# A change to a kernel

A Trainium2 kernel in raw Bass for eight cores. Each change is traced through the code before it is run; then its result is given, and at the end why.

## The inputs

From the reference program:

~~~python
kernel_name = 'mk_cond_seq_d1_seqx_r2_7b0f0c'
~~~

The reference program's inputs, by name, type and shape, before any split over the cores:

~~~text
x: float32 [2, 2048, 512]
cond_1024: float32 [2, 512]
L0_cond_ln1_w: float32 [512]
L0_cond_ln1_b: float32 [512]
L0_cond_ln2_w: float32 [512]
L0_cond_ln2_b: float32 [512]
L0_cond_ada_w: float32 [512, 3072]
L0_cond_ada_b: float32 [3072]
L0_cond_qkv_w: float32 [512, 1536]
L0_cond_qkv_b: float32 [1536]
L0_cond_proj_w: float32 [512, 512]
L0_cond_proj_b: float32 [512]
L0_cond_fc1_w: float32 [512, 2048]
L0_cond_fc1_b: float32 [2048]
L0_cond_fc2_w: float32 [2048, 512]
L0_cond_fc2_b: float32 [512]
~~~

## The kernel

This version passes the check below. Parts that the changes do not touch are left out, as marked.

~~~python
from contextlib import ExitStack
import numpy as np
import concourse.bass as bass
from concourse import mybir
F32 = mybir.dt.float32
F32R = mybir.dt.float32r
ALU = mybir.AluOpType
ACT = mybir.ActivationFunctionType
AX_X = mybir.AxisListType.X
NCORES = 8
P = 128
B, L, D = 2, 2048, 512
H, HD = 16, 32
FF = 4 * D
LN_EPS = 1e-5
KT = D // P
FT = FF // P
PER_ROW = NCORES // B
CH = L // PER_ROW
NCH = L // CH
TT = CH // P
HG = P // HD
NG = H // HG
NKT = L // P
SCALE = 1.0 / float(np.sqrt(np.float32(HD)))
NADA = 6
STACK = 3 * HD
C_COND, C_LN1W, C_LN1B, C_LN2W, C_LN2B = 0, 4, 8, 12, 16
C_ADAB = 20
C_QKVB = C_ADAB + NADA * KT
C_FC1B = C_QKVB + 3 * KT
N_COLS = C_FC1B + FT
OUT = []
# ... lines 34 to 42 left out
U = {item: u for u, item in enumerate(OUT)}
FIRST = [U[("k", c, 0)] for c in range(NCH)] + [len(OUT)]
KQ = [item for item in OUT if item[0] in "kq"]
NBANK = 3
NST = 3
MXQ = HG * TT
MX = MXQ * NCH
AHEAD = 8
TURN_AT = NKT - 2
MX_COUNTS = (HG,) * TURN_AT + (2, AHEAD - 2)
RING = 4
LAG = 2
PAIRS, QUADS = NKT // 2, NKT // 4
LAST = NG - 1
EARLY = 4
def split_terms(a_hi, a_lo, b_hi, b_lo):
    return ((a_hi, b_hi), (a_hi, b_lo), (a_lo, b_hi))
def max_use(s, k):
    return (MX + 1) * s + k
def turn_use(s):
    return (MX + 1) * s + MX
MX_INSIDE = ((0,) * 9 + (2, 3, 3), (1,) * 9 + (3,) * 3, (1,) * 9 + (3,) * 3, (2, 2, 0, 0, 5, 5, 6, 8))
def maxima_in_phase1(u):
    counts = [n for chunk in MX_INSIDE for n in chunk]
    at = sum(counts[:u])
    return [(m // MX, m % MX) for m in range(at, at + counts[u])]
HEADS = range(HG)
DVE_ADDS = {5: [("quad", 0, 0)], 7: [("quad", 0, 1)], 8: [("quad", 0, 2)], 9: [("quad", 0, 3)]}
QUADS_BY_POOL = (1,)
RUNNING = 6
DVE_ADDS_LAST = {6: [("running", 1, j) for j in HEADS], 8: [("running", 2, j) for j in HEADS],
                 9: [("pair", 3, j) for j in HEADS] + [("running", 3, j) for j in HEADS], 11: [("running", 4, j) for j in HEADS],
                 12: [("running", 5, j) for j in HEADS], 15: [("pair", 7, j) for j in HEADS]}
def dve_adds(s):
    return DVE_ADDS_LAST if s == LAST else DVE_ADDS
def maxima_in_step(s, kt):
    if kt < TURN_AT:
        return [(s + 1, k) for k in range(AHEAD + sum(MX_COUNTS[:kt]), AHEAD + sum(MX_COUNTS[:kt + 1]))] if s + 1 < NG else []
    return [(s + 2, k) for k in range(sum(MX_COUNTS[TURN_AT:kt]), sum(MX_COUNTS[TURN_AT:kt + 1]))] if s + 2 < NG else []
def tile_at(pos):
    return pos - 1
def on_dve(s, what, which):
    return any((what, which, 0) in adds for adds in dve_adds(s).values())
def by_dve(s, p):
    return on_dve(s, "pair", p)
def quad_engine(s, q):
    if on_dve(s, "quad", q):
        return "dve"
    return "pool" if s < LAST and q in QUADS_BY_POOL else None
def sum_units(s):
    if s == LAST:
        return [(0, True), (RUNNING, False), (RUNNING + 1, True)]
    units = []
    for q in range(QUADS):
        if quad_engine(s, q):
            units.append((2 * q, True))
        else:
            units += [(2 * q, False), (2 * q + 1, True)]
    return units
SUMS_AT = {0: 10, 2: 12, 4: 15, 5: NKT + 1, 6: NKT + 1, 7: NKT + 2}
SUMS_AT_LAST = {0: NKT, 6: NKT, 7: NKT}
DEN_AT, RECIP_AT, NORM_AT = 3, 6, 10
def pair_slot(s, p):
    return p % 4 if s < LAST or p == 0 else 1 + (p - 1) % 3
def all_summed(s):
    return sum(ends for a in range(s + 1) for _, ends in sum_units(a))
def sums_at(s, p):
    return (SUMS_AT_LAST if s == LAST else SUMS_AT)[p]
def overlay(nc, ctx, name, *layouts):
    made, size = {}, 0
    for layout in layouts:
        with ExitStack() as trial:
            for n, shape, dt in layout:
                made[n] = trial.enter_context(nc.sbuf_tensor(n, shape, dt))
        size = max(size, sum(int(np.prod(shape[1:])) for _, shape, _ in layout))
    ctx.enter_context(nc.sbuf_tensor(f"{name}_space", [P, size], F32))
    return made
def build(nc, ins, out):
    with ExitStack() as ctx:
        def sb(name, shape, dt=F32):
            return ctx.enter_context(nc.sbuf_tensor(name, shape, dt))
        def sem(name):
            return ctx.enter_context(nc.semaphore(name))
        k_dram = nc.dram_tensor("k_dram", [NG, 2, P, L], F32)
        q_dram = nc.dram_tensor("q_dram", [NG, 2, P, CH], F32)
        rec_dram = nc.dram_tensor("rec_dram", [HG, CH], F32)
        ident = sb("ident", [P, P])
        pick4 = sb("pick4", [P, P])
        ones = sb("ones", [P, HD])
# ... lines 132 to 145 left out
        W = [P, KT, D]
# ... lines 147 to 183 left out
        prob, pair = [r[f"prob{n}"] for n in range(RING)], [r[f"pair{n}"] for n in range(4)]
# ... lines 185 to 191 left out
        bank = [ctx.enter_context(nc.psum_tensor(f"bank{n}", [P, CH], F32)) for n in range(8)]
# ... lines 193 to 195 left out
        o_ps, den_ps = bank[6], bank[7]
# ... lines 197 to 214 left out
        zeroed, pick_zeroed, consts_set, ident_done, ones_set = sem("zeroed"), sem("pick_zeroed"), sem("consts_set"), sem("ident_done"), sem("ones_set")
# ... lines 216 to 220 left out
        stats_done, mv_done, eps_done, rstd_done = sem("stats_done"), sem("mv_done"), sem("eps_done"), sem("rstd_done")
        xn_done, turned, h32_done, hT_hi_done, hT_done = sem("xn_done"), sem("turned"), sem("h32_done"), sem("hT_hi_done"), sem("hT_done")
        out_full, hi_done = sem("out_full"), sem("hi_done")
        out_free = [sem(f"out_free{n}") for n in range(NBANK)]
        mx_full, mx_free, m16_done, mrow_done = sem("mx_full"), sem("mx_free"), sem("m16_done"), sem("mrow_done")
        s_full, exp_done, values_done, sums_done = sem("s_full"), sem("exp_done"), sem("values_done"), sem("sums_done")
        pool_pairs, dve_pairs, pool_quads, dve_quads, running_sums = sem("pool_pairs"), sem("dve_pairs"), sem("pool_quads"), sem("dve_quads"), sem("running_sums")
        o_copied, den_copied, rec_done, norm_done = sem("o_copied"), sem("den_copied"), sem("rec_done"), sem("norm_done")
        den_spread, rec_stored, rec_loaded, den_turned, rec_spread, rec_turned = sem("den_spread"), sem("rec_stored"), sem("rec_loaded"), sem("den_turned"), sem("rec_spread"), sem("rec_turned")
        wp_gated, wp_hi_done, wp_lo_done, res_biased = sem("wp_gated"), sem("wp_hi_done"), sem("wp_lo_done"), sem("res_biased")
        w1_hi_done, w1_lo_done = sem("w1_hi_done"), sem("w1_lo_done")
        w2_gated, w2_hi_done, w2_lo_done = sem("w2_gated"), sem("w2_hi_done"), sem("w2_lo_done")
        a_hi_done, a_hi_tiles, a_lo_done = sem("a_hi_done"), sem("a_hi_tiles"), sem("a_lo_done")
# ... lines 234 to 236 left out
        def freed(u):
            return out_free[u % NBANK], u // NBANK + 1
        def stored(n):
            kind, c, g = KQ[n]
            return (k_stored[g], 16 * (c + 1)) if kind == "k" else (q_stored[g], 16)
        def score_bank(n):
            m = n - HG * NKT * LAST
            return ring_ps[n % NBANK] if m < 0 else (ring_ps + mx_ps)[m % (2 * NBANK)]
        def f_bank(f):
            return bank[f - 2] if 2 <= f < EARLY else f_ps[f % 2]
        def last_in_bank(f):
            return f - EARLY if f < EARLY + 2 else f - 2
        def turn_bank(n):
            return tr_first[n] if n < TT else tr_ps[n % 2]
        def pair_added(s, p, j):
            mine = by_dve(s, p)
            before = sum(by_dve(a, b) == mine for a in range(NG) for b in range(PAIRS) if (a, b) < (s, p))
            return (dve_pairs if mine else pool_pairs), HG * before + j + 1
        def quad_added(s, q, j):
            by = quad_engine(s, q)
            before = sum(quad_engine(a, b) == by for a in range(NG) for b in range(QUADS) if (a, b) < (s, q))
            return (dve_quads if by == "dve" else pool_quads), HG * before + j + 1
        def running_added(p, j):
            return HG * (p - 1) + j + 1
        def add_pair(engine, s, p, j):
            n = PAIRS * s + p
            if s == LAST and p >= 4:
                engine.wait_ge(running_sums, running_added(p - 3, j))
            elif j == 0 and n >= 4:
                engine.wait_ge(sums_done, (n - 4) // 2 + 1)
            engine.wait_ge(exp_done, HG * (NKT * s + 2 * p + 1) + j + 1)
            engine.tensor_tensor(pair[pair_slot(s, p)][:, j, :], prob[2 * p % RING][:, j, :], prob[(2 * p + 1) % RING][:, j, :],
                                 ALU.add).then_inc(dve_pairs if by_dve(s, p) else pool_pairs, 1)
        def add_quad(engine, s, q, j):
            engine.wait_ge(*pair_added(s, 2 * q, j))
            engine.wait_ge(*pair_added(s, 2 * q + 1, j))
            even, odd = pair[2 * q % 4], pair[(2 * q + 1) % 4]
            engine.tensor_tensor(even[:, j, :], even[:, j, :], odd[:, j, :], ALU.add).then_inc(
                dve_quads if quad_engine(s, q) == "dve" else pool_quads, 1)
        def add_running(engine, s, p, j):
            if p == 1:
                engine.wait_ge(*pair_added(s, 0, j))
            else:
                engine.wait_ge(running_sums, running_added(p - 1, j))
            engine.wait_ge(*pair_added(s, p, j))
            engine.tensor_tensor(pair[0][:, j, :], pair[0][:, j, :], pair[pair_slot(s, p)][:, j, :], ALU.add).then_inc(running_sums, 1)
        x_v = ins["x"].rearrange("(t p) d -> p t d", p=P)
        out_v = out.rearrange("(t p) d -> p t d", p=P)
        block = ctx.enter_context(nc.Block())
        @block.sync
        def _(sp):
            def load_x(h):
                if h >= 2:
                    sp.wait_ge(xn_done, 2 * h - 2)
                sp.dma_start(x_in[h % 2][:, :, :], x_v[:, 2 * h:2 * h + 2, :]).then_inc(x_loaded[h % 2], 16)
            def load_ada(n):
                sp.dma_start(ada[n][:, :, :], ins["ada_w"][n].rearrange("(k p) n -> p k n", p=P)).then_inc(ada_loaded[n], 16)
            def load_wk(n):
                half = slice(2 * n, 2 * n + 2)
                sp.dma_start(w_raw[0][:, half, :], ins["qkv_w"].rearrange("(k p) n -> p k n", p=P)[:, half, D:2 * D]).then_inc(wk_loaded[n], 16)
            def stage_out(n, u):
                kind, c, g = KQ[n]
                sp.wait_ge(*freed(u))
                dst = k_dram[g, :, :, c * CH:(c + 1) * CH] if kind == "k" else q_dram[g, :, :, :]
                sp.dma_start(dst.rearrange("s p t -> p s t"), st[n % NST][:, :, :].bitcast(F32)).then_inc(stored(n)[0], 16)
            def load_k(g, c):
                sp.wait_ge(k_stored[g], 16 * (c + 1))
                for at, half in enumerate((0, 0, 1)):
                    sp.dma_start(ks[g % 2][at * HD:(at + 1) * HD, :, c * CH:(c + 1) * CH].bitcast(F32),
                                 k_dram[g, half, :, c * CH:(c + 1) * CH].rearrange("(j p) t -> p j t", p=HD)).then_inc(k_loaded[g][c], 16)
            def load_q(g):
                sp.wait_ge(q_stored[g], 16)
                for at, half in enumerate((0, 1, 0)):
                    sp.dma_start(qs[g % 3][at * HD:(at + 1) * HD, :, :].bitcast(F32),
                                 q_dram[g, half].rearrange("(j p) t -> p j t", p=HD)).then_inc(q_loaded[g], 16)
            def store_max(s):
                sp.wait_ge(mrow_done, s + 1)
                sp.dma_start(qs[s % 3][STACK:STACK + 1, :, :].bitcast(F32).rearrange("o j (q p) -> o (j q) p", p=P),
                             mrow[:, :].bitcast(F32)).then_inc(m_loaded[s], 16)
            def invert(s):
                sp.wait_ge(den_copied, s + 1)
                sp.dma_start(den_flat[:, :], rec[0:P:HD, :].rearrange("j (r q) -> j r q", r=HD)).then_inc(den_spread, 16)
                sp.wait_ge(rec_done, s + 1)
                sp.dma_start(rec_dram[:, :].rearrange("j (r q) -> (j r) q", r=HD), rec_flat[:, :]).then_inc(rec_stored, 16)
                sp.wait_ge(rec_stored, 16 * (s + 1))
                sp.dma_start(rec[:, :], rec_dram[:, None, :].to_broadcast([HG, HD, CH])).then_inc(rec_loaded, 16)
            sp.dma_start(cols[:, :], ins["cols"]).then_inc(cols_loaded, 16)
            load_x(0)
# ... lines 325 to 383 left out
            def load_w1(n):
                sp.dma_start(w1_raw[n][:, :, :], ins["fc1_w"].rearrange("(k p) n -> p k n", p=P)[:, :, n * D:(n + 1) * D]).then_inc(w1_loaded[n], 16)
            def load_w2(n):
                sp.dma_start(w2_raw[n][:, :, :], ins["fc2_w"].rearrange("(f p) n -> p f n", p=P)[:, 4 * n:4 * n + 4, :]).then_inc(w2_loaded[n], 16)
            load_w1(0)
            invert(2)
            sp.wait_ge(s_full, HG * NKT * NG)
            load_w2(0)
            sp.wait_ge(values_done, NKT * NG)
            sp.wait_ge(pool_pairs, pair_added(LAST, PAIRS - 2, HG - 1)[1])
            sp.wait_ge(dve_pairs, pair_added(LAST, PAIRS - 1, HG - 1)[1])
            for n in range(1, 4):
                load_w1(n)
                load_w2(n)
                if n == 1:
                    sp.wait_ge(norm_done, LAST + TT)
                    sp.dma_start(b2_bc[:, :], ins["fc2_b"][None, :].to_broadcast([P, D])).then_inc(b2_loaded, 16)
# ... lines 401 to 405 left out
        def _(pool):
# ... lines 407 to 409 left out
            nc.gpsimd.affine_select(out=ident[:, :], in_=ident[:, :], compare_op=ALU.not_equal, fill=1.0, base=0,
                                    pattern=[[-1, P]], channel_multiplier=1).then_inc(ident_done, 1)
            nc.gpsimd.memset(ones[:, :], 1.0).then_inc(consts_set, 1)
            def rstds(n, slot):
                pool.wait_ge(eps_done, n + 1)
                nc.gpsimd.tensor_tensor(rstd[:, slot:slot + 1], var_eps[:, slot:slot + 1], minus_half[:, :], ALU.pow).then_inc(rstd_done, 1)
# ... lines 416 to 423 left out
            nc.gpsimd.memset(ks[0][STACK:STACK + 1, :, :].bitcast(F32), 1.0).then_inc(ones_set, 1)
            pool.wait_ge(ones_set, 1)
            for n in range(TT, NKT):
                rstds(n, n % TT)
            for s in range(NG):
                for p in range(PAIRS):
                    if not by_dve(s, p):
                        for j in range(HG):
                            add_pair(pool, s, p, j)
                    if p % 2 == 1 and quad_engine(s, p // 2) == "pool":
                        for j in range(HG):
                            add_quad(pool, s, p // 2, j)
            def gate_w2(n):
                pool.wait_ge(w2_loaded[n], 16)
                nc.gpsimd.tensor_tensor(w2_raw[n][:, :, :], w2_raw[n][:, :, :], gates[:, 1:2, :].to_broadcast([P, 4, D]), ALU.mult).then_inc(w2_gated, 1)
# ... lines 439 to 447 left out
            for k in range(TT):
                pool.wait_ge(xm_done, k + 1)
                nc.gpsimd.tensor_tensor(xres[:, k, :], xres[:, k, :], b2_bc[:, :], ALU.add).then_inc(x1_biased, 1)
        @block.tensor
        def _(pe):
            def partials(dst, n, sem_):
                pe.wait_ge(ada_loaded[n], 16)
                for k in range(KT):
                    last = nc.tensor.matmul(dst[k * HD:(k + 1) * HD, :], silu_rep[:, k, :], ada[n][:, k, :], start=True, stop=True)
                last.then_inc(sem_, 1)
            def columns(dst, n, sem_):
                for m in range(KT):
                    last = nc.tensor.matmul(dst[:, m:m + 1], part[:, n % 2, m * P:(m + 1) * P], pick4[:, 0:1], start=True, stop=True)
                last.then_inc(sem_, 1)
            def transposes(n):
                pe.wait_ge(xn_done, n + 1)
                if n >= TT:
                    pe.wait_ge(h32_done, n - 1)
                for j in range(KT):
                    last = nc.tensor.transpose(turn_bank(n)[:, j, :], xn[n % 2][:, j * P:(j + 1) * P], ident[:, :])
                last.then_inc(turned, 1)
            def maximum(s, k):
                c, j, q = k // MXQ, k // TT % HG, k % TT
                if k == 0:
                    pe.wait_ge(q_loaded[s], 48)
                if j == 0 and q == 0:
                    pe.wait_ge(k_loaded[s][c], 48)
                n = max_use(s, k)
                if n >= NBANK:
                    pe.wait_ge(mx_free, n - NBANK + 1)
                nc.tensor.matmul(mx_ps[n % NBANK][:, :], qs[s % 3][0:STACK, j, q * P:(q + 1) * P],
                                 ks[s % 2][0:STACK, j, c * CH:(c + 1) * CH], start=True, stop=True).then_inc(mx_full, 1)
            def turn_max(s):
                n = turn_use(s)
                pe.wait_ge(m16_done, s + 1)
                pe.wait_ge(mx_free, n - NBANK + 1)
                nc.tensor.transpose(mx_ps[n % NBANK][0:MXQ, 0:P], m16[:, :], ident[:, :]).then_inc(mx_full, 1)
# ... lines 485 to 539 left out
            def first_outputs(u, half):
                pe.wait_ge(hT_done, 2 * half + 2)
                tok, f = slice(half * CH // 2, (half + 1) * CH // 2), slice(u * P, (u + 1) * P)
                for k in range(KT):
                    if half == 0 and u == 0 and k % 2 == 0:
                        pe.wait_ge(wk_lo_done, k // 2 + 1)
                    for n, (lhs, rhs) in enumerate(split_terms(w_hi[0][:, k, f], w_lo[0][:, k, f], hT_hi[0][:, k, tok], hT_lo[0][:, k, tok])):
                        last = nc.tensor.matmul(ring_ps[u][:, tok], lhs, rhs, start=(k == 0 and n == 0), stop=(k == KT - 1 and n == 2))
                if half == 1:
                    last.then_inc(out_full, 1)
# ... lines 550 to 562 left out
            def score(s, kt, j):
                n = HG * (NKT * s + kt) + j
                m = n - HG * NKT * LAST
                if m >= 2 * NBANK:
                    pe.wait_ge(exp_done, n - 2 * NBANK + 1)
                elif m >= NBANK:
                    pe.wait_ge(mx_free, turn_use(LAST) + 1)
# ... lines 570 to 573 left out
                else:
                    pe.wait_ge(exp_done, n - NBANK + 1)
                nc.tensor.matmul(score_bank(n)[:, :], ks[s % 2][:, j, kt * P:(kt + 1) * P], qs[s % 3][:, j, :],
                                 start=True, stop=True).then_inc(s_full, 1)
            def values(s, kt):
                if kt == 0 and s >= 1:
                    pe.wait_ge(o_copied, s)
                pe.wait_ge(exp_done, HG * (NKT * s + kt + 1))
                for j in range(HG):
                    f = slice(s * P + j * HD, s * P + (j + 1) * HD)
                    last = nc.tensor.matmul(o_ps[j * HD:(j + 1) * HD, :], vs[:, kt, f], prob[kt % RING][:, j, :],
                                            start=(kt == 0), stop=(kt == NKT - 1))
                last.then_inc(values_done, 1)
            def key_sums(s, p, ends):
                if p == 0 and s >= 1:
                    pe.wait_ge(den_copied, s)
                if s == LAST and p == 0:
                    pe.wait_ge(running_sums, running_added(RUNNING - 1, HG - 1))
                else:
                    pe.wait_ge(*(quad_added(s, p // 2, HG - 1) if quad_engine(s, p // 2) else pair_added(s, p, HG - 1)))
                for j in range(HG):
                    last = nc.tensor.matmul(den_ps[j * HD:(j + 1) * HD, :], ones[:, :], pair[pair_slot(s, p)][:, j, :],
                                            start=(p == 0), stop=((p, ends) == sum_units(s)[-1]))
                if ends:
                    last.then_inc(sums_done, 1)
            def proj(k, g):
                tok = slice(k * P, (k + 1) * P)
                for n, (lhs, rhs) in enumerate(split_terms(a_hi[:, g, tok], a_lo[:, g, tok], wp_hi[:, g, :], wp_lo[:, g, :])):
                    last = nc.tensor.matmul(proj_ps[k][:, :], lhs, rhs, start=(g == 0 and n == 0), stop=(g == LAST and n == 2))
                return last
            for s in range(NG):
                pe.wait_ge(m_loaded[s], 16)
# ... lines 606 to 610 left out
                for kt in range(NKT):
                    todo = maxima_in_step(s, kt)
                    turning = s + 1 < NG and kt == TURN_AT
                    for j in range(HG):
                        score(s, kt, j)
                        if turning and j == 2:
                            turn_max(s + 1)
                        if not turning or j == HG - 1:
                            for m in todo[len(todo) * j // HG:len(todo) * (j + 1) // HG] if not turning else todo:
                                maximum(*m)
                        if j == 0:
                            if kt >= LAG:
                                values(s, kt - LAG)
                            elif s >= 1:
                                values(s - 1, NKT - LAG + kt)
                    for p, ends in sum_units(s):
                        if sums_at(s, p) == kt:
                            key_sums(s, p, ends)
                    if s >= 1:
                        for p, ends in sum_units(s - 1):
                            if sums_at(s - 1, p) == NKT + kt:
                                key_sums(s - 1, p, ends)
            def turn_den():
                pe.wait_ge(den_copied, NG)
                for q in range(TT):
                    last = nc.tensor.transpose(den_turn[:, q, :], rec[:, q * P:(q + 1) * P], ident[:, :])
                last.then_inc(den_turned, 1)
            def turn_rec():
                pe.wait_ge(rec_spread, 1)
                for q in range(TT):
                    last = nc.tensor.transpose(rec_ps[:, q * P:(q + 1) * P], rec[:, q * P:(q + 1) * P], ident[:, :])
                last.then_inc(rec_turned, 1)
            def proj_last(k):
                pe.wait_ge(a_lo_done, LAST + k + 1)
                proj(k, LAST).then_inc(proj_full, 1)
            def turn_m(k):
                pe.wait_ge(xm_done, k + 1)
                if k == 0:
                    pe.wait_ge(o_copied, NG)
                if k >= 2:
                    pe.wait_ge(h32m_done, k - 1)
                for j in range(KT):
                    last = nc.tensor.transpose(tr_ps[k % 2][:, j, :], xm[k % 2][:, j * P:(j + 1) * P], ident[:, :])
                last.then_inc(xm_turned, 1)
            values(LAST, NKT - 2)
            values(LAST, NKT - 1)
            for p, ends in sum_units(LAST):
                if sums_at(LAST, p) >= NKT:
                    key_sums(LAST, p, ends)
            def fc1(f, half=None):
                if half is None:
                    if f % 4 == 0:
                        pe.wait_ge(w1_lo_done, f // 4 + 1)
                    pe.wait_ge(g32_done, last_in_bank(f) + 1)
                    tok = slice(0, CH)
                else:
                    tok = slice(half * CH // 2, (half + 1) * CH // 2)
                n, at = f // 4, slice(f % 4 * P, (f % 4 + 1) * P)
                for k in range(KT):
                    for m, (lhs, rhs) in enumerate(split_terms(w1_hi[n][:, k, at], w1_lo[n][:, k, at], h2_hi[:, k, tok], h2_lo[:, k, tok])):
                        last = nc.tensor.matmul(f_bank(f)[:, tok], lhs, rhs, start=(k == 0 and m == 0), stop=(k == KT - 1 and m == 2))
                if half != 0:
                    last.then_inc(f_full, 1)
# ... lines 674 to 688 left out
            def early_fc1(f):
                if f == 0:
                    pe.wait_ge(w1_lo_done, 1)
                    pe.wait_ge(norm_done, LAST + TT)
                    pe.wait_ge(h2_done, 2)
                if f >= 2:
                    pe.wait_ge(x1_done, f - 1)
                fc1(f, 0)
# ... lines 697 to 733 left out
        def _(act):
            def modulate(n):
                act.wait_ge(mod_done, 2)
                act.wait_ge(turned, n + 1)
                if n >= 2:
                    act.wait_ge(hT_done, n - 1)
                for j in range(KT):
                    last = nc.scalar.activation(h32[n % 2][:, j, :], turn_bank(n)[:, j, :], ACT.Identity,
                                                bias=mod_b[:, 0, j:j + 1], scale=mod_w[:, 0, j:j + 1])
                last.then_inc(h32_done, 1)
            act.wait_ge(cols_loaded, 16)
            nc.scalar.activation(expc[:, :], cols[:, C_COND:C_COND + KT], ACT.Exp, scale=-1.0).then_inc(expc_done, 1)
            for n in range(2):
                act.wait_ge(part_full, n + 1)
                nc.scalar.activation(part[:, n, :], mx_ps[n][:, :], ACT.Copy).then_inc(part_done, 1)
            def upper(n):
                act.wait_ge(w_loaded[n], 16)
                nc.scalar.activation(w_hi[n][:, :, :], w_raw[n][:, :, :], ACT.Copy).then_inc(w_hi_done, 1)
            def upper_k(n):
                act.wait_ge(wk_loaded[n], 16)
                nc.scalar.activation(w_hi[0][:, 2 * n:2 * n + 2, :], w_raw[0][:, 2 * n:2 * n + 2, :], ACT.Copy).then_inc(wk_hi_done[n], 1)
            upper_k(0)
# ... lines 756 to 762 left out
            for u, (kind, c, i) in enumerate(OUT):
                src = ring_ps[u % NBANK]
                if kind in "kq":
                    n = KQ.index((kind, c, i))
                    act.wait_ge(out_full, u + 1)
                    if n >= NST:
                        act.wait_ge(*stored(n - NST))
                    at = C_QKVB + (KT if kind == "k" else 0) + i
                    nc.scalar.activation(st[n % NST][:, 0, :], src[:, :], ACT.Identity, bias=cols[:, at:at + 1]).then_inc(hi_done, 1)
                elif kind == "v":
                    act.wait_ge(out_full, u + 1)
                    nc.scalar.activation(vs[:, TT * c + i, :], src[:, :], ACT.Copy).then_inc(out_free[u % NBANK], 1)
                elif kind == "part":
                    act.wait_ge(out_full, u + 1)
                    nc.scalar.activation(part[:, i % 2, :], src[:, :], ACT.Copy).then_inc(out_free[u % NBANK], 1)
                pos = u - FIRST[c]
                at = tile_at(pos)
                if c + 1 < NCH and at in (1, 3, 5, 7):
                    modulate(TT * (c + 1) + at // 2)
            def exponential(s, kt, j):
                n = NKT * s + kt
                act.wait_ge(s_full, HG * n + j + 1)
                if n >= RING:
                    act.wait_ge(values_done, n - RING + 1)
                    act.wait_ge(*pair_added((n - RING) // NKT, (n - RING) % NKT // 2, j))
                nc.scalar.activation(prob[kt % RING][:, j, :], score_bank(HG * n + j)[:, :], ACT.Exp, scale=SCALE).then_inc(exp_done, 1)
            def copy_outputs(s):
                act.wait_ge(values_done, NKT * (s + 1))
                nc.scalar.activation(aT[:, s, :], o_ps[:, :], ACT.Copy).then_inc(o_copied, 1)
            def upper1(n):
                act.wait_ge(w1_loaded[n], 16)
                if n == 1:
                    act.wait_ge(sums_done, all_summed(LAST))
                nc.scalar.activation(w1_hi[n][:, :, :], w1_raw[n][:, :, :], ACT.Copy).then_inc(w1_hi_done, 1)
            def copy_denominators(s):
                act.wait_ge(sums_done, all_summed(s))
                if s >= 1:
                    act.wait_ge(norm_done, s)
                nc.scalar.activation(rec[:, :], den_ps[:, :], ACT.Copy).then_inc(den_copied, 1)
            for s in range(NG):
                for kt in range(NKT):
# ... lines 804 to 811 left out
            def upper_a(k):
                act.wait_ge(norm_done, LAST + k + 1)
                tok, at = slice(k * P, (k + 1) * P), C_QKVB + 2 * KT + LAST
                nc.scalar.activation(a_hi[:, LAST, tok], aT[:, LAST, tok], ACT.Identity, bias=cols[:, at:at + 1]).then_inc(a_hi_tiles, 1)
            def upper2(n):
                act.wait_ge(w2_gated, n + 1)
                if n == 0:
                    act.wait_ge(values_done, NKT * NG)
                nc.scalar.activation(w2_hi[n][:, :, :], w2_raw[n][:, :, :], ACT.Copy).then_inc(w2_hi_done, 1)
            def upper_m(k):
                act.wait_ge(xm_turned, k + 1)
                if k >= 2:
                    act.wait_ge(h2_done, k - 1)
                for j in range(KT):
                    last = nc.scalar.activation(h32m[k % 2][:, j, :], tr_ps[k % 2][:, j, :], ACT.Identity,
                                                bias=mod_b[:, 1, j:j + 1], scale=mod_w[:, 1, j:j + 1])
                last.then_inc(h32m_done, 1)
                act.wait_ge(h32m_done, k + 1)
                nc.scalar.activation(h2_hi[:, :, k * P:(k + 1) * P], h32m[k % 2][:, :, :], ACT.Copy).then_inc(h2_hi_done, 1)
            upper_a(0)
# ... lines 832 to 851 left out
        def _(dve):
            def tile_stats(n, x, slot):
                nc.vector.bn_stats(stats[:, slot, :], x).then_inc(stats_done, 1)
                dve.wait_ge(stats_done, n + 1)
                nc.vector.tensor_copy(scrap[:, 0:2], cols[:, 0:2])
                nc.vector.bn_aggr(mv[:, slot, :], stats[:, slot, :]).then_inc(mv_done, 1)
                dve.wait_ge(mv_done, n + 1)
                nc.vector.tensor_scalar(var_eps[:, slot:slot + 1], mv[:, slot, 1:2], LN_EPS, None, ALU.add).then_inc(eps_done, 1)
            def x_stats(n):
                dve.wait_ge(x_loaded[n // 2 % 2], 16 * (n // 4 + 1))
                tile_stats(n, x_in[n // 2 % 2][:, n % 2, :], n % TT)
            def normalise(n):
                dve.wait_ge(rstd_done, n + 1)
                if n >= 2:
                    dve.wait_ge(turned, n - 1)
                slot = n % TT
                nc.vector.tensor_scalar(xn[n % 2][:, :], x_in[n // 2 % 2][:, n % 2, :], mv[:, slot, 0:1], rstd[:, slot:slot + 1],
                                        ALU.subtract, ALU.mult).then_inc(xn_done, 1)
            def split_h(n):
                c, tok = n // TT, slice(n % TT * P, (n % TT + 1) * P)
                dve.wait_ge(h32_done, n + 1)
                if n % TT == 0 and c >= 1:
                    dve.wait_ge(out_full, max(FIRST[max(c - 1, 0)], 1))
                nc.vector.tensor_copy(hT_hi[c % 2][:, :, tok], h32[n % 2][:, :, :]).then_inc(hT_hi_done, 1)
                dve.wait_ge(hT_hi_done, n + 1)
                nc.vector.tensor_tensor(hT_lo[c % 2][:, :, tok], h32[n % 2][:, :, :], hT_hi[c % 2][:, :, tok].bitcast(F32),
                                        ALU.subtract).then_inc(hT_done, 1)
            def lower(n):
                dve.wait_ge(w_hi_done, n)
                nc.vector.tensor_tensor(w_lo[n][:, :, :], w_raw[n][:, :, :], w_hi[n][:, :, :].bitcast(F32), ALU.subtract).then_inc(w_lo_done, 1)
            def modulation(n):
                lw, lb = ((C_LN1W, C_LN1B), (C_LN2W, C_LN2B))[n]
                scale, shift = mod[:, 2 * n + 1, :], mod[:, 2 * n, :]
                nc.vector.scalar_tensor_tensor(mod_w[:, n, :], scale, 1.0, cols[:, lw:lw + KT], ALU.add, ALU.mult).then_inc(mod_done, 1)
                nc.vector.scalar_tensor_tensor(mod_t[:, n, :], scale, 1.0, cols[:, lb:lb + KT], ALU.add, ALU.mult).then_inc(mod_tmp, 1)
                dve.wait_ge(mod_tmp, n + 1)
                nc.vector.tensor_tensor(mod_b[:, n, :], mod_t[:, n, :], shift, ALU.add).then_inc(mod_done, 1)
            def maximum(s, k):
                n = max_use(s, k)
                c, jq = k // MXQ, k % MXQ
                dve.wait_ge(mx_full, n + 1)
                nc.vector.tensor_reduce(mpart[:, jq, c:c + 1], mx_ps[n % NBANK][:, :], AX_X, ALU.max).then_inc(mx_free, 1)
            def combine(s):
                dve.wait_ge(mx_free, max_use(s, MX - 1) + 1)
                nc.vector.tensor_reduce(m16[:, :], mpart[:, :, :], AX_X, ALU.max).then_inc(m16_done, 1)
            def negate(s):
                n = turn_use(s)
                dve.wait_ge(mx_full, n + 1)
                if s >= 1:
                    dve.wait_ge(m_loaded[s - 1], 16)
                nc.vector.tensor_scalar(mrow[:, :], mx_ps[n % NBANK][0:MXQ, 0:P], -1.0, None, ALU.mult).then_inc(mrow_done, 1)
                dve.wait_ge(mrow_done, s + 1)
                nc.vector.tensor_copy(scrap[:, 0:2], cols[:, 0:2]).then_inc(mx_free, 1)
# ... lines 905 to 918 left out
            def modulation_column(n):
                dve.wait_ge(col_full, n + 1)
                nc.vector.tensor_tensor(mod[:, n, :], ring_ps[n][:, 0:KT], cols[:, C_ADAB + n * KT:C_ADAB + (n + 1) * KT], ALU.add).then_inc(col_done, 1)
                if n == 1:
                    dve.wait_ge(col_done, 2)
                    modulation(0)
# ... lines 925 to 973 left out
            def reciprocals(s):
                dve.wait_ge(den_spread, 16 * (s + 1))
                nc.vector.reciprocal(rec_flat[:, :], den_flat[:, :]).then_inc(rec_done, 1)
            def late_work():
                def gate_wp():
                    dve.wait_ge(wp_loaded, 16)
                    nc.vector.tensor_tensor(wp_raw[:, :, :], wp_raw[:, :, :], gates[:, 0:1, :].to_broadcast([P, KT, D]), ALU.mult).then_inc(wp_gated, 1)
                def gate_bias():
                    dve.wait_ge(tail_loaded, 32)
                    nc.vector.tensor_tensor(bp_bc[:, :], bp_bc[:, :], gates[:, 0, :], ALU.mult).then_inc(res_biased, 1)
                def add_bias():
                    dve.wait_ge(res_biased, 1)
                    nc.vector.tensor_tensor(xres[:, :, :], xres[:, :, :], bp_bc[:, :].rearrange("p (o d) -> p o d", o=1).to_broadcast([P, TT, D]), ALU.add).then_inc(res_biased, 1)
                def wp_upper():
                    dve.wait_ge(wp_gated, 1)
                    nc.vector.tensor_copy(wp_hi[:, :, :], wp_raw[:, :, :]).then_inc(wp_hi_done, 1)
                def wp_lower():
                    dve.wait_ge(wp_hi_done, 1)
                    nc.vector.tensor_tensor(wp_lo[:, :, :], wp_raw[:, :, :], wp_hi[:, :, :].bitcast(F32), ALU.subtract).then_inc(wp_lo_done, 1)
                def w1_upper():
                    dve.wait_ge(w1_loaded[0], 16)
                    nc.vector.tensor_copy(w1_hi[0][:, :, :], w1_raw[0][:, :, :]).then_inc(w1_hi_done, 1)
                def w1_lower():
                    dve.wait_ge(w1_hi_done, 1)
                    nc.vector.tensor_tensor(w1_lo[0][:, :, :], w1_raw[0][:, :, :], w1_hi[0][:, :, :].bitcast(F32), ALU.subtract).then_inc(w1_lo_done, 1)
                def split_a(g):
                    at = C_QKVB + 2 * KT + g
                    dve.wait_ge(norm_done, g + 1)
                    dve.wait_ge(res_biased, 2)
                    nc.vector.tensor_scalar(a_hi[:, g, :], aT[:, g, :], cols[:, at:at + 1], None, ALU.add).then_inc(a_hi_done, 1)
                    dve.wait_ge(a_hi_done, g + 1)
                    nc.vector.scalar_tensor_tensor(a_lo[:, g, :], aT[:, g, :], cols[:, at:at + 1], a_hi[:, g, :].bitcast(F32),
                                                   ALU.add, ALU.subtract).then_inc(a_lo_done, 1)
                return {4: [gate_wp, wp_upper, wp_lower], 5: [gate_bias, add_bias], 6: [w1_upper], 9: [w1_lower, lambda: split_a(0)],
                        14: [lambda: split_a(1)], 15: [lambda: split_a(2)]}
            late = late_work()
            for s in range(NG):
                for kt in range(NKT):
                    if s + 1 < NG and kt == TURN_AT:
                        combine(s + 1)
                        negate(s + 1)
                    for m in maxima_in_step(s, kt):
                        maximum(*m)
                    for what, which, j in dve_adds(s).get(kt, ()):
                        {"pair": add_pair, "quad": add_quad, "running": add_running}[what](dve, s, which, j)
                    if s >= 1:
                        if kt == RECIP_AT:
                            reciprocals(s - 1)
                        if kt == NORM_AT:
                            dve.wait_ge(rec_loaded, 16 * s)
                            dve.wait_ge(o_copied, s)
# ... lines 1025 to 1028 left out
            def normalise_a(k):
                tok = slice(k * P, (k + 1) * P)
                nc.vector.tensor_tensor(aT[:, LAST, tok], aT[:, LAST, tok], rec_ps[:, tok], ALU.mult).then_inc(norm_done, 1)
            def lower_a(k):
                tok, at = slice(k * P, (k + 1) * P), C_QKVB + 2 * KT + LAST
                dve.wait_ge(a_hi_tiles, k + 1)
                nc.vector.scalar_tensor_tensor(a_lo[:, LAST, tok], aT[:, LAST, tok], cols[:, at:at + 1], a_hi[:, LAST, tok].bitcast(F32),
                                               ALU.add, ALU.subtract).then_inc(a_lo_done, 1)
            def residual(k):
                dve.wait_ge(proj_full, k + 1)
                dve.wait_ge(res_biased, 2)
                nc.vector.tensor_tensor(xres[:, k, :], proj_ps[k][:, :], xres[:, k, :], ALU.add).then_inc(x1_done, 1)
                dve.wait_ge(x1_done, k + 1)
                tile_stats(NKT + k, xres[:, k, :], k)
            def normalise_m(k):
                dve.wait_ge(rstd_done, NKT + k + 1)
                if k >= 2:
                    dve.wait_ge(xm_turned, k - 1)
                nc.vector.tensor_scalar(xm[k % 2][:, :], xres[:, k, :], mv[:, k, 0:1], rstd[:, k:k + 1], ALU.subtract, ALU.mult).then_inc(xm_done, 1)
            def split_m(k):
                tok = slice(k * P, (k + 1) * P)
                dve.wait_ge(h2_hi_done, k + 1)
                nc.vector.tensor_tensor(h2_lo[:, :, tok], h32m[k % 2][:, :, :], h2_hi[:, :, tok].bitcast(F32), ALU.subtract).then_inc(h2_done, 1)
# ... lines 1052 to 1055 left out
            nc.vector.tensor_copy(rec[:, :].rearrange("p (n r) -> p n r", r=HD),
                                  rec_flat[:, :].rearrange("p (n o) -> p n o", o=1).to_broadcast([P, TT * HG, HD])).then_inc(rec_spread, 1)
            dve.wait_ge(rec_turned, 1)
            dve.wait_ge(o_copied, NG)
            def lower2(n):
                dve.wait_ge(w2_hi_done, n + 1)
                nc.vector.tensor_tensor(w2_lo[n][:, :, :], w2_raw[n][:, :, :], w2_hi[n][:, :, :].bitcast(F32), ALU.subtract).then_inc(w2_lo_done, 1)
            def lower1(n):
                dve.wait_ge(w1_hi_done, n + 1)
                nc.vector.tensor_tensor(w1_lo[n][:, :, :], w1_raw[n][:, :, :], w1_hi[n][:, :, :].bitcast(F32), ALU.subtract).then_inc(w1_lo_done, 1)
            def quarter2(k):
                dve.wait_ge(w2_hi_done, 1)
                done = nc.vector.tensor_tensor(w2_lo[0][:, k, :], w2_raw[0][:, k, :], w2_hi[0][:, k, :].bitcast(F32), ALU.subtract)
                if k == KT - 1:
                    done.then_inc(w2_lo_done, 1)
            def quarter1(k):
                dve.wait_ge(w1_hi_done, 2)
                done = nc.vector.tensor_tensor(w1_lo[1][:, k, :], w1_raw[1][:, k, :], w1_hi[1][:, k, :].bitcast(F32), ALU.subtract)
                if k == KT - 1:
                    done.then_inc(w1_lo_done, 1)
# ... lines 1076 to 1118 left out
_COLUMNS = ("ln1_w", "ln1_b", "ln2_w", "ln2_b", "ada_b", "qkv_b", "fc1_b")
_WHOLE = ("qkv_w", "ada_b", "proj_w", "proj_b", "fc1_w", "fc2_w", "fc2_b")
def build_program(nc, shapes):
    ins = {name: nc.dram_tensor(f"in_{name}", shape, F32, kind="ExternalInput").ap() for name, shape in shapes.items()}
    out = nc.dram_tensor("out_0", (CH, D), F32, kind="ExternalOutput").ap()
    build(nc, ins, out)
# ... lines 1125 to 1132 left out
    for core in range(NCORES):
# ... lines 1134 to 1146 left out
~~~

## The check

Each version is built for the chip and then run in the instruction-level simulator with its race detector on. The run must end, and the outputs must be finite and agree with the reference within bounds. A version can fail by a data race, a semaphore race, a deadlock, NaN or inf, wrong values, a read of memory that it has not written, or a refusal by the build. The simulator fills memory that was never written with NaN and refuses most reads of bytes that still belong to an earlier tile. The race detector takes semaphore waits and drains, with what follows from them, as order. Queue order serves between TensorE's matmuls and transposes, except in the row-tile case below; on another engine it does not order a compute instruction's write after an earlier compute instruction's read, whatever the distance. It also counts as data races, when nothing orders them, two engines on one PSUM bank and 32-partition quadrant, reads included; two matmuls from different row tiles of one tiling mode into one bank and quadrant; and two Pool instructions in which different Q7 cores both read or both write the same 16 partitions, the cores being counted from each operand's start partition. A wait on an engine's compute instruction covers its earlier compute instructions. Most reads of SBUF or PSUM bytes last written under another tensor's name are refused, padding included.

## Change 1, to the kernel above

~~~diff
--- before.py
+++ after.py
@@ -69,12 +69,12 @@
 HEADS = range(HG)
 DVE_ADDS = {5: [("quad", 0, 0)], 7: [("quad", 0, 1)], 8: [("quad", 0, 2)], 9: [("quad", 0, 3)]}
 QUADS_BY_POOL = (1,)
-RUNNING = 6
-DVE_ADDS_LAST = {6: [("running", 1, j) for j in HEADS], 8: [("running", 2, j) for j in HEADS],
-                 9: [("pair", 3, j) for j in HEADS] + [("running", 3, j) for j in HEADS], 11: [("running", 4, j) for j in HEADS],
-                 12: [("running", 5, j) for j in HEADS], 15: [("pair", 7, j) for j in HEADS]}
+LAST_PAIRS = (0, 2, 4, 5)
+LAST_PAIR_AT = {0: 6, 2: 10, 4: 14, 5: 16}
+def paired(s, p):
+    return s < LAST or p in LAST_PAIRS
 def dve_adds(s):
-    return DVE_ADDS_LAST if s == LAST else DVE_ADDS
+    return {} if s == LAST else DVE_ADDS
 def maxima_in_step(s, kt):
     if kt < TURN_AT:
         return [(s + 1, k) for k in range(AHEAD + sum(MX_COUNTS[:kt]), AHEAD + sum(MX_COUNTS[:kt + 1]))] if s + 1 < NG else []
@@ -90,8 +90,6 @@
         return "dve"
     return "pool" if s < LAST and q in QUADS_BY_POOL else None
 def sum_units(s):
-    if s == LAST:
-        return [(0, True), (RUNNING, False), (RUNNING + 1, True)]
     units = []
     for q in range(QUADS):
         if quad_engine(s, q):
@@ -100,14 +98,11 @@
             units += [(2 * q, False), (2 * q + 1, True)]
     return units
 SUMS_AT = {0: 10, 2: 12, 4: 15, 5: NKT + 1, 6: NKT + 1, 7: NKT + 2}
-SUMS_AT_LAST = {0: NKT, 6: NKT, 7: NKT}
 DEN_AT, RECIP_AT, NORM_AT = 3, 6, 10
 def pair_slot(s, p):
-    return p % 4 if s < LAST or p == 0 else 1 + (p - 1) % 3
+    return p % 4 if s < LAST else LAST_PAIRS.index(p)
 def all_summed(s):
-    return sum(ends for a in range(s + 1) for _, ends in sum_units(a))
-def sums_at(s, p):
-    return (SUMS_AT_LAST if s == LAST else SUMS_AT)[p]
+    return QUADS * (s + 1) if s < LAST else QUADS * LAST + 1
 def overlay(nc, ctx, name, *layouts):
     made, size = {}, 0
     for layout in layouts:
@@ -224,7 +219,7 @@
         out_free = [sem(f"out_free{n}") for n in range(NBANK)]
         mx_full, mx_free, m16_done, mrow_done = sem("mx_full"), sem("mx_free"), sem("m16_done"), sem("mrow_done")
         s_full, exp_done, values_done, sums_done = sem("s_full"), sem("exp_done"), sem("values_done"), sem("sums_done")
-        pool_pairs, dve_pairs, pool_quads, dve_quads, running_sums = sem("pool_pairs"), sem("dve_pairs"), sem("pool_quads"), sem("dve_quads"), sem("running_sums")
+        pool_pairs, dve_pairs, pool_quads, dve_quads = sem("pool_pairs"), sem("dve_pairs"), sem("pool_quads"), sem("dve_quads")
         o_copied, den_copied, rec_done, norm_done = sem("o_copied"), sem("den_copied"), sem("rec_done"), sem("norm_done")
         den_spread, rec_stored, rec_loaded, den_turned, rec_spread, rec_turned = sem("den_spread"), sem("rec_stored"), sem("rec_loaded"), sem("den_turned"), sem("rec_spread"), sem("rec_turned")
         wp_gated, wp_hi_done, wp_lo_done, res_biased = sem("wp_gated"), sem("wp_hi_done"), sem("wp_lo_done"), sem("res_biased")
@@ -250,19 +245,15 @@
             return tr_first[n] if n < TT else tr_ps[n % 2]
         def pair_added(s, p, j):
             mine = by_dve(s, p)
-            before = sum(by_dve(a, b) == mine for a in range(NG) for b in range(PAIRS) if (a, b) < (s, p))
+            before = sum(paired(a, b) and by_dve(a, b) == mine for a in range(NG) for b in range(PAIRS) if (a, b) < (s, p))
             return (dve_pairs if mine else pool_pairs), HG * before + j + 1
         def quad_added(s, q, j):
             by = quad_engine(s, q)
             before = sum(quad_engine(a, b) == by for a in range(NG) for b in range(QUADS) if (a, b) < (s, q))
             return (dve_quads if by == "dve" else pool_quads), HG * before + j + 1
-        def running_added(p, j):
-            return HG * (p - 1) + j + 1
         def add_pair(engine, s, p, j):
-            n = PAIRS * s + p
-            if s == LAST and p >= 4:
-                engine.wait_ge(running_sums, running_added(p - 3, j))
-            elif j == 0 and n >= 4:
+            n = PAIRS * s + pair_slot(s, p) if s == LAST else PAIRS * s + p
+            if j == 0 and n >= 4:
                 engine.wait_ge(sums_done, (n - 4) // 2 + 1)
             engine.wait_ge(exp_done, HG * (NKT * s + 2 * p + 1) + j + 1)
             engine.tensor_tensor(pair[pair_slot(s, p)][:, j, :], prob[2 * p % RING][:, j, :], prob[(2 * p + 1) % RING][:, j, :],
@@ -273,13 +264,6 @@
             even, odd = pair[2 * q % 4], pair[(2 * q + 1) % 4]
             engine.tensor_tensor(even[:, j, :], even[:, j, :], odd[:, j, :], ALU.add).then_inc(
                 dve_quads if quad_engine(s, q) == "dve" else pool_quads, 1)
-        def add_running(engine, s, p, j):
-            if p == 1:
-                engine.wait_ge(*pair_added(s, 0, j))
-            else:
-                engine.wait_ge(running_sums, running_added(p - 1, j))
-            engine.wait_ge(*pair_added(s, p, j))
-            engine.tensor_tensor(pair[0][:, j, :], pair[0][:, j, :], pair[pair_slot(s, p)][:, j, :], ALU.add).then_inc(running_sums, 1)
         x_v = ins["x"].rearrange("(t p) d -> p t d", p=P)
         out_v = out.rearrange("(t p) d -> p t d", p=P)
         block = ctx.enter_context(nc.Block())
@@ -390,8 +374,7 @@
             sp.wait_ge(s_full, HG * NKT * NG)
             load_w2(0)
             sp.wait_ge(values_done, NKT * NG)
-            sp.wait_ge(pool_pairs, pair_added(LAST, PAIRS - 2, HG - 1)[1])
-            sp.wait_ge(dve_pairs, pair_added(LAST, PAIRS - 1, HG - 1)[1])
+            sp.wait_ge(*pair_added(LAST, LAST_PAIRS[-1], HG - 1))
             for n in range(1, 4):
                 load_w1(n)
                 load_w2(n)
@@ -427,7 +410,7 @@
                 rstds(n, n % TT)
             for s in range(NG):
                 for p in range(PAIRS):
-                    if not by_dve(s, p):
+                    if paired(s, p) and not by_dve(s, p):
                         for j in range(HG):
                             add_pair(pool, s, p, j)
                     if p % 2 == 1 and quad_engine(s, p // 2) == "pool":
@@ -587,15 +570,26 @@
             def key_sums(s, p, ends):
                 if p == 0 and s >= 1:
                     pe.wait_ge(den_copied, s)
-                if s == LAST and p == 0:
-                    pe.wait_ge(running_sums, running_added(RUNNING - 1, HG - 1))
+                if s == LAST:
+                    pe.wait_ge(*pair_added(s, p, HG - 1))
                 else:
                     pe.wait_ge(*(quad_added(s, p // 2, HG - 1) if quad_engine(s, p // 2) else pair_added(s, p, HG - 1)))
                 for j in range(HG):
                     last = nc.tensor.matmul(den_ps[j * HD:(j + 1) * HD, :], ones[:, :], pair[pair_slot(s, p)][:, j, :],
-                                            start=(p == 0), stop=((p, ends) == sum_units(s)[-1]))
+                                            start=(p == 0), stop=(s < LAST and (p, ends) == sum_units(s)[-1]))
                 if ends:
                     last.then_inc(sums_done, 1)
+            def direct_sums(kt):
+                for j in range(HG):
+                    last = nc.tensor.matmul(den_ps[j * HD:(j + 1) * HD, :], ones[:, :], prob[kt % RING][:, j, :],
+                                            start=False, stop=(kt == NKT - 1))
+                if kt == NKT - 1:
+                    last.then_inc(sums_done, 1)
+            def values_last(kt):
+                pe.wait_ge(exp_done, HG * (NKT * LAST + kt + 1))
+                if not paired(LAST, kt // 2):
+                    direct_sums(kt)
+                values(LAST, kt)
             def proj(k, g):
                 tok = slice(k * P, (k + 1) * P)
                 for n, (lhs, rhs) in enumerate(split_terms(a_hi[:, g, tok], a_lo[:, g, tok], wp_hi[:, g, :], wp_lo[:, g, :])):
@@ -619,16 +613,22 @@
                             for m in todo[len(todo) * j // HG:len(todo) * (j + 1) // HG] if not turning else todo:
                                 maximum(*m)
                         if j == 0:
-                            if kt >= LAG:
+                            if kt >= LAG and s == LAST:
+                                values_last(kt - LAG)
+                                for p in LAST_PAIRS:
+                                    if LAST_PAIR_AT[p] == kt:
+                                        key_sums(s, p, False)
+                            elif kt >= LAG:
                                 values(s, kt - LAG)
                             elif s >= 1:
                                 values(s - 1, NKT - LAG + kt)
-                    for p, ends in sum_units(s):
-                        if sums_at(s, p) == kt:
-                            key_sums(s, p, ends)
+                    if s < LAST:
+                        for p, ends in sum_units(s):
+                            if SUMS_AT[p] == kt:
+                                key_sums(s, p, ends)
                     if s >= 1:
                         for p, ends in sum_units(s - 1):
-                            if sums_at(s - 1, p) == NKT + kt:
+                            if SUMS_AT[p] == NKT + kt:
                                 key_sums(s - 1, p, ends)
             def turn_den():
                 pe.wait_ge(den_copied, NG)
@@ -652,11 +652,9 @@
                 for j in range(KT):
                     last = nc.tensor.transpose(tr_ps[k % 2][:, j, :], xm[k % 2][:, j * P:(j + 1) * P], ident[:, :])
                 last.then_inc(xm_turned, 1)
-            values(LAST, NKT - 2)
-            values(LAST, NKT - 1)
-            for p, ends in sum_units(LAST):
-                if sums_at(LAST, p) >= NKT:
-                    key_sums(LAST, p, ends)
+            values_last(NKT - 2)
+            key_sums(LAST, LAST_PAIRS[-1], False)
+            values_last(NKT - 1)
             def fc1(f, half=None):
                 if half is None:
                     if f % 4 == 0:
@@ -784,7 +782,8 @@
                 act.wait_ge(s_full, HG * n + j + 1)
                 if n >= RING:
                     act.wait_ge(values_done, n - RING + 1)
-                    act.wait_ge(*pair_added((n - RING) // NKT, (n - RING) % NKT // 2, j))
+                    if paired((n - RING) // NKT, (n - RING) % NKT // 2):
+                        act.wait_ge(*pair_added((n - RING) // NKT, (n - RING) % NKT // 2, j))
                 nc.scalar.activation(prob[kt % RING][:, j, :], score_bank(HG * n + j)[:, :], ACT.Exp, scale=SCALE).then_inc(exp_done, 1)
             def copy_outputs(s):
                 act.wait_ge(values_done, NKT * (s + 1))
@@ -1015,7 +1014,7 @@
                     for m in maxima_in_step(s, kt):
                         maximum(*m)
                     for what, which, j in dve_adds(s).get(kt, ()):
-                        {"pair": add_pair, "quad": add_quad, "running": add_running}[what](dve, s, which, j)
+                        {"pair": add_pair, "quad": add_quad}[what](dve, s, which, j)
                     if s >= 1:
                         if kt == RECIP_AT:
                             reciprocals(s - 1)
~~~

### Trace

1. The diff in order, without judgement.
- Schedule constants: `RUNNING` and `DVE_ADDS_LAST` go. `LAST_PAIRS = (0, 2, 4, 5)`, `LAST_PAIR_AT = {0: 6, 2: 10, 4: 14, 5: 16}` and `paired` arrive. `dve_adds(LAST)` becomes empty.
- `sum_units`, `pair_slot`, `all_summed`: the special case for LAST in `sum_units` goes, pairs 0, 2, 4, 5 take slots 0 to 3, and the last total is `QUADS * LAST + 1`.
- Semaphore `running_sums` and `add_running` are removed. `pair_added` counts paired tiles only, and `add_pair` has a new slot wait.
- SP: one `pool_pairs` wait replaces two waits before the late w1/w2 loads.
- Pool: skips unpaired pairs in the last group.
- PE: `key_sums` changes its wait and stop. New `direct_sums` writes `den_ps` (bank 7) from `prob`. `values_last`, the step loop and the tail are rewritten.
- ACT: `exponential` skips the pair wait for unpaired tiles.
- DVE: dispatch without "running".

2. Constants. NG = 4, LAST = 3, NKT = 16, PAIRS = 8, QUADS = 4, HG = 4, RING = 4. Among quads, only 0 is on DVE and 1 on Pool. Units for s < 3 are (0,T), (2,T), (4,F), (5,T), (6,F), (7,T), so four increments of `sums_done` per group. `all_summed(2)` = 12. For the last group only `direct_sums(15)` increments, giving 13 = 4*3 + 1. The totals agree.

3. Are the pair slots of the last group free when Pool writes them? Pair 0: n = 24, wait `sums_done` >= (24-4)//2+1 = 11. Slot 0 last held group 2's pair 4, summed by the unit ending in pair 5, the 11th increment. Pair 2: slot 1, n = 25, but j == 0 waits 10+1 = 11, which covers pair 5 of group 2. Pairs 4 and 5: n = 26 and 27, wait 12, covering pairs 6 and 7. Each slot is used once within group 3. Closed by `engine.wait_ge(sums_done, (n - 4) // 2 + 1)`.

4. Pair counters. Groups 0 to 2 have all 24 pairs on Pool. `pair_added(3, 0, 3)` = 4*24+4 = 100, `(3, 2, 3)` = 104, `(3, 4, 3)` = 108, `(3, 5, 3)` = 112. Pool issues them in that order, so the counts match.

5. Can ACT overwrite a `prob` tile that `direct_sums` still reads? Tile 2 of group 3 is n = 50, overwritten by n = 54, which waits `values_done` >= 51. `values_last(2)` issues `direct_sums(2)` before `values(LAST, 2)`, and matmuls start and complete in program order, so the increment covers the direct reads. For paired tiles the pair wait remains: n = 48+4 waits `pair_added(3, 0, j)`. When n-RING lies in group 2, `paired` is true. No hole in the ring.

6. Now the order of writes to `den_ps` on PE, across the start of group 3. Group 2's leftovers come from `SUMS_AT` 17, 17, 18: pairs 5 and 6 at kt = 1, pair 7 at kt = 2. (Pair 4 is at kt = 15 of group 2.) The 12th `sums_done` is therefore issued at the end of step kt = 2.
For s = 3, `if kt >= LAG and s == LAST: values_last(kt - LAG)`:
- kt = 2, 3: `values_last(0)`, `(1)`, pair 0 is paired, no direct sums.
- kt = 4: `values_last(2)`. `paired(3, 1)` is false, so `direct_sums(2)` writes `den_ps` with `start=False`.
- kt = 5: `direct_sums(3)`, again `start=False`.
- kt = 6: `values_last(4)`, then `key_sums(3, 0, False)` with `pe.wait_ge(den_copied, s)` and `start=(p == 0)` true.
The first two accumulations precede both the `den_copied` wait and the clearing matmul.

7. Question: does anything order `direct_sums(2)` after ACT's `rec <- den_ps` of group 2? That copy is `nc.scalar.activation(rec[:, :], den_ps[:, :], ACT.Copy)`, after `sums_done` >= 12. Its call lies in left-out lines 804 to 811. `DEN_AT` = 3 is the printed constant for it, evidently step kt = 3 of the next group.
PE's waits up to that point: `score(3, 4, 0)` has n = 4*52 = 208, m = 16, so it waits `exp_done` >= 208-6+1 = 203. `values_last(2)` waits `exp_done` >= 4*(48+2+1) = 204, which is exactly the end of ACT's tile kt = 2. A copy placed at step 3 comes after those exponentials on ACT's queue, so this wait does not cover it. `values` waits `o_copied` only at kt = 0 and concerns bank 6. Left-out lines 606 to 610 run before kt = 0 of group 3, before `key_sums(2, 7)` is issued, so they cannot wait for this copy without a deadlock. The first `den_copied` >= 3 wait is at kt = 6.

8. The timing makes this an actual overlap as well. ACT ends tile 2 and reaches the copy near tile 3. PE, released by that same `exp_done` = 204, issues four matmuls into bank 7, all four quadrants. The Trainium skill's PSUM page says that a TensorE write and a ScalarE read of one bank and quadrant at once collide. Even apart in time, nothing orders the pair. The copy could also read group 2 sums with group 3's tile 2 added.

9. Values. When `direct_sums(2)` and `(3)` run, the bits of bank 7 are set by group 2, so they add onto the old sums. At kt = 6 `key_sums(3, 0)` starts with `start=True` on each of the four quadrants, and by the same PSUM rule the bits are cleared and the data overwritten. Tiles 2 and 3 vanish from group 3's denominators: 14 of 16 key tiles are summed. Heads 12 to 15 are normalised too large by about one seventh. This is finite and certain on every schedule, a second fault behind the ordering one.

10. The remaining places. Later sums: pair 2 at kt = 10, pair 4 at kt = 14, pair 5 in the tail; direct tiles 6, 7, 12 to 15 follow the start. `key_sums(LAST, 5, False)` precedes `values_last(15)`, whose `direct_sums(15)` increments. SP's late loads wait `values_done` >= 64, which covers all PE reads of `prob` and `pair`, and `pool_pairs` >= 112 covers Pool. `direct_sums` operands: `prob` is the moving operand already used by `values`, and `ones` is used as before; the shapes [128,32] and [128,512] fit one bank.

11. Is there a deadlock? Pair 0 needs exponentials 0 and 1 and `sums_done` 11, issued at kt = 1. Pair 4 needs 12, issued at kt = 2. Exponential 14 waits pair 5, which needs tiles 10 and 11 and the same 12 `sums_done`. There is no cycle.

12. Weighing. Two faults share one cause, the direct sums of tiles 2 and 3 running ahead of `key_sums(3, 0)`. The unordered PE write against ACT's read of bank 7 is met first, in step kt = 4 of group 3, and a happens-before detector sees it on every schedule if the copy sits at `DEN_AT`. The lost tiles are the second fault. The forecast is a data race, with wrong values behind it.

Verdict before the run: it fails with a data race (chance of passing: 2 in 100).

### Result

The version failed with a data race.

~~~text
PsumBankConflict: PSUM bank conflict (core 0): Activation READ(bank7) and the earlier PE WRITE(bank7) both use PSUM bank 7, partitions 0-31, and nothing orders them: the earlier instruction is PE instruction #1304 and engine Activation is only synchronized with PE instructions through #1300.
Prior Instruction I-2603 :  PE Matmult wait:S[exp_done]>=204 out=[dt.float32@bank7_set:[[512, 32], [1, 512]]] in=[dt.float32@prob2_set:[[2048, 128], [1, 512]], dt.float32@ones_set:[[32, 128], [1, 32]]] start_tensor_calc=False stop_tensor_calc=False tile_size=(128, 32) tile_position=(0, 0) 
Current Instruction I-4423 : ACT Activation wait:S[norm_done]>=2 out=[dt.float32@rec_set:[[512, 128], [1, 512]]] in=[dt.float32@bank7_set:[[512, 128], [1, 512]], 0, 1, 0] func=ActivationFunctionType.Copy  update:S[den_copied]++1
~~~

## Trying a fix

Steps 6 and 7 found it: PE #1304, I-2603, with `exp_done` >= 204 and `prob2`, is the first matmul of `direct_sums(2)`; I-4423 is group 2's `den_ps` copy. `key_sums(3, 0)`, with the `den_copied` wait and `start=True`, must precede it, which also mends step 9.

~~~diff
--- before.py
+++ after.py
@@ -71,5 +71,5 @@
 QUADS_BY_POOL = (1,)
 LAST_PAIRS = (0, 2, 4, 5)
-LAST_PAIR_AT = {0: 6, 2: 10, 4: 14, 5: 16}
+LAST_PAIR_AT = {0: 4, 2: 10, 4: 14, 5: 16}
 def paired(s, p):
     return s < LAST or p in LAST_PAIRS
@@ -615,8 +615,8 @@
                         if j == 0:
                             if kt >= LAG and s == LAST:
-                                values_last(kt - LAG)
                                 for p in LAST_PAIRS:
                                     if LAST_PAIR_AT[p] == kt:
                                         key_sums(s, p, False)
+                                values_last(kt - LAG)
                             elif kt >= LAG:
                                 values(s, kt - LAG)
~~~

At kt = 4 PE now waits `den_copied` >= 3 and clears bank 7 before `direct_sums(2)`, so the copy is ordered and all 16 tiles are counted. The new risk is a deadlock: the copy, likely in ACT's step 3, needs only scores through tile 3 and 12 `sums_done`, all issued earlier, and pair 0 needs only exponentials 0 and 1 and 11 sums. Counts are unchanged. What remains is a hidden fault in the left-out tail. Chance of passing: 91 in 100.

The patched version passed the check.

The run confirms that the patch cures the race and passes with its bank clear ahead of tile 2; it was not run on a chip. Besides `den_copied`, `values_last(2)` now follows pair 0's wait, and the swap also puts pairs 2 and 4 ahead of their steps' values. The forecast's "needs only" omits `act.wait_ge(norm_done, s)`, met in group 2; the copy's place is a guess at left-out lines.

## Why change 1 failed

The rule is in the message and on the Trainium skill's PSUM page: two engines on one bank and quadrant must be ordered. Before the change, `key_sums(LAST, 0, True)` wrote `den_ps` first, behind `pe.wait_ge(den_copied, s)`, and its `start` cleared the bank.

A chip could be harmed by the missing order too: if the two accesses overlap, that page gives a collision error and wrong read data, and without an overlap ACT could still read group 2's sums with tile 2 added.

The trace in hindsight. The forecast was right, and steps 6 and 7 decided it. Step 7 placed the copy at `DEN_AT` = 3 by a guess over left-out lines; the message confirms that the copy is not ordered with the write, but does not print its step. Step 8 goes too far when it says that the timing makes "an actual overlap": it rests on the same guess, and the message shows only a missing order. The second fault, step 9's loss of tiles 2 and 3, was never seen in a run, since the race came first; the patched version does not have it, because pair 0's clearing matmul now comes before tile 2's direct sum.

To carry over. When a new matmul is put ahead of the old first one of a PSUM accumulation group, check that both the wait for the previous group's reader and the `start` flag come before it or move to it.
